# A change to a kernel

A Trainium2 kernel in raw Bass. Each change is traced through the code before it is run; then its result is given, and at the end why.

## The inputs

From the reference program:

~~~python
kernel_name = 'mk_vit_tower_d2_tok_img768_r4_172b73'
~~~

The reference program's inputs, by name, type and shape:

~~~text
x: float32 [128, 3, 64, 64]
L0_tok_ln_gamma: float32 [3840]
L0_tok_ln_beta: float32 [3840]
L0_tok_W: float32 [192, 3840]
L0_tok_b: float32 [192]
L0_attn_w_qkv: float32 [576, 192]
L0_attn_b_qkv: float32 [576]
L0_attn_w_proj: float32 [192, 192]
L0_attn_b_proj: float32 [192]
L0_ffn_gate_w: float32 [192, 4]
L0_ffn_gate_b: float32 [4]
L0_ffn_gate_center: float32 [4]
L0_ffn_w1: float32 [4, 192, 768]
L0_ffn_b1: float32 [4, 768]
L0_ffn_w2: float32 [4, 768, 192]
L0_ffn_b2: float32 [4, 192]
L1_attn_w_key: float32 [512, 192]
L1_attn_w_value: float32 [512, 192]
L1_attn_w_query: float32 [512, 192]
L1_attn_w_gate: float32 [8, 192]
L1_attn_w_out: float32 [192, 512]
L1_ffn_w_fc: float32 [192, 6144]
L1_ffn_w_proj: float32 [6144, 192]
L1_ffn_w_gate: float32 [192, 8]
~~~

## The kernel

This version passes the check below. Parts that the changes do not touch are left out, as marked.

~~~python
from contextlib import ExitStack
import concourse.bass as bass
from concourse import mybir
F32 = mybir.dt.float32
BF16 = mybir.dt.bfloat16
I32 = mybir.dt.int32
I16 = mybir.dt.int16
U32 = mybir.dt.uint32
ALU = mybir.AluOpType
ACT = mybir.ActivationFunctionType
AX = mybir.AxisListType
IMGS, CH, SIDE = 128, 3, 64
# ... lines 13 to 15 left out
TOKS = IMGS * NTOK
# ... lines 17 to 22 left out
HEADS, HD = 12, 16
K1 = DIM - 128
ROUND = 12582912.0
BIASES = 9
# ... lines 27 to 46 left out
TRIPLES = [(P, b) for b in COLS for P in range(2)]
TOK_ROWS = (0, 3, 1, 2)
SUM_AT = {"y0": 0, "y3": 6, "m2": 2, "y1": 4, "y2": 0}
# ... lines 50 to 62 stand in the diff
          gate0_w, gate0_b, ffn0_a, ffn0_b, ffn0_2, ffn0_b2, lin_q, lin_kT, lin_vT, lin_oT, lin_gT,
          gate1_w, ffn1_a, ffn1_b, ffn1_2, rows0, rows1, made0, made1, out):
    with ExitStack() as ctx:
        def sb(name, shape, dt=F32):
            return ctx.enter_context(nc.sbuf_tensor(name, shape, dt))
        sems = {}
        def sem(name):
            if name not in sems:
                sems[name] = ctx.enter_context(nc.semaphore(name))
            return sems[name]
        cst = sb("cst", [128, C_END])
        h = sb("h", [128, NTOK, DIM])
        xn = sb("xn", [128, NTOK, DIM])
        xT0 = sb("xT0", [128, TOKS])
        xT1 = sb("xT1", [128, TOKS])
        arena = sb("arena", [128, 33024])
        stat = sb("stat", [128, 512])
        def view(off, shape, dt=F32, parts=slice(0, 128)):
            words = 1
            for n in shape:
                words *= n
            if dt in (BF16, I16):
                words //= 2
            v = arena[parts, off:off + words]
            if dt != F32:
                v = v.bitcast(dt)
            if len(shape) == 2:
                v = v.rearrange("p (a b) -> p a b", a=shape[0])
            if len(shape) == 3:
                v = v.rearrange("p (a b c) -> p a b c", a=shape[0], b=shape[1])
            if len(shape) == 4:
                v = v.rearrange("p (a b c d) -> p a b c d", a=shape[0], b=shape[1], c=shape[2])
            return v
# ... lines 96 to 98 left out
        key_mask = [stat[:, 216 + x:217 + x] for x in range(4)]
        at = 0
# ... lines 101 to 112 left out
        padded = view(at, [2, 10, 10]); at += 200
        by_row = view(at, [2, 5, 10]); at += 100
        rows4 = view(at, [2, 4, 10]); at += 80
# ... lines 116 to 126 stand in the diff
        proj_b_col = sb("proj_b_col", [96, 2])
        wrow = sb("wrow", [96, 2, 3, 128])
        low = sb("low", [128, 7, DIM])
        identb_sb = sb("identb", [128, 128], BF16)
        pbc = sb("pbc", [128, 2, DIM])
        f0_at = 21504
        F1 = dict(n=1, E=E1, sel=2, tiles=TILES1, rows=K1, w1a=ffn1_a, w1b=ffn1_b, w2=view(0, [E1 * HCH * DIM]),
                  seg=C_SEG + E0 * 16, src=rows1, made=made1)
        F0 = dict(n=0, E=E0, sel=1, tiles=TILES0, rows=K1 + 1, w1a=ffn0_a, w1b=ffn0_b, w2=view(f0_at, [E0 * HCH * DIM]),
                  seg=C_SEG, src=rows0, made=made0)
# ... lines 137 to 140 left out
        b1_rows = sb("b1_rows", [E0 * HCH, 128])
        b1_all = sb("b1_all", [128, E0 * HCH])
        gate_w0 = [sb("gate0_w0", [128, E0]), sb("gate1_w0", [128, E1])]
        gate_w1 = [sb("gate0_w1", [128, E0]), sb("gate1_w1", [128, E1])]
        gate_c = sb("gate_c", [128, E0])
        gate_neg = [[sb(f"gate{n}_neg{c}", [rows, E]) for c, rows in enumerate((128, K1))] for n, E in enumerate((E0, E1))]
        gate_b = sb("gate_b", [128, E0])
        rt = sb("rt", [128, 1664])
        from_i = sb("from_i", [128, 40], I32)
        to_i = sb("to_i", [128, 40], I32)
        iota_bf = sb("iota_bf", [128, 128], BF16)
        below_bf, ones_bf = sb("below_bf", [128, 128], BF16), sb("ones_bf", [128, 128], BF16)
        te_i = sb("te_i", [1, 4, 40], I32)
        pk = sb("pk", [128, 2, NTOK])
# ... lines 155 to 161 left out
        at = E1 * HCH * DIM
# ... lines 163 to 177 left out
        PT = view(at, [TOKS]); at += TOKS
# ... lines 179 to 195 left out
        def up_bank(u, half):
            return 1 + 2 * (u % 3) + half
        def in_tile(F):
            per = 16 * F["sel"]
            return xT1[:, 512:512 + per * F["tiles"]].bitcast(BF16).rearrange("p (c a k) -> p c a k", c=per, a=2)
        def one_hot(F):
            cols = 16 * F["E"] * F["sel"]
            return rt[:, 512:512 + cols // 2].bitcast(BF16)
# ... lines 204 to 208 left out
        kk0 = view(0, [64, 128]); kk1 = view(26880, [32, 128])
        q0 = view(8192, [TOKS]); q1 = view(10240, [TOKS])
        S = view(12288, [16, HEADS * 16]); S_odd = view(18432, [16, HEADS * 16])
        v_sb = view(15360, [16, DIM])
        dist = view(21504, [3072], BF16)
        nq = view(23040, [3072], I16)
        rsum, rmin, rmax = view(24576, [192]), view(24768, [192]), stat[:, 288:480]
# ... lines 216 to 222 stand in the diff
        aqT0 = view(10752, [TOKS], BF16); aqT1 = view(11776, [TOKS], BF16)
        pp = view(12800, [16, DIM])
        pq = view(15872, [16, DIM])
        ps = ctx.enter_context(nc.psum_tensor("ps", [128, 8, 512], F32))
        def o_of(tq):
            return half_ps[tq // 2][:, 4 * DIM * (tq % 2):4 * DIM * (tq % 2) + 4 * DIM]
        def turned_to(dst, tq):
            return dst[:, 512 * tq:512 * tq + 512].rearrange("p (t j c) -> p j t c", t=4, j=4)
        def turned_from(src):
            return src.rearrange("p (j t c) -> p j t c", t=4, j=4)
        def o1_of(tq):
            return o1[:, 4 * tq:4 * tq + 4, :].rearrange("p j (h d) -> p h j d", h=HEADS)
        half_ps = [ps[:, b:b + 3, :].rearrange("p a b -> p (a b)") for b in (0, 5)]
# ... lines 236 to 240 left out
        def of_row(x, i):
            return x.rearrange("p (b t) -> p b t", t=NTOK)[:, :, 4 * i:4 * i + 4]
        def of_keys(kk, which, i):
            return kk.rearrange("p x (s a t) -> p x s a t", s=4, a=2)[:, :, which, :, 4 * i:4 * i + 4]
        def of_pairs(ap, odd):
            return ap.rearrange("p (x o a t) -> p x o a t", o=2, a=2, t=ap.shape[1] // IMGS)[:, :, odd]
# ... lines 247 to 253 left out
        def gate_ps(n):
            at = 432 + 16 * n
            E = (E0, E1)[n]
# ... lines 257 to 265 left out
        def qk_ps(n, parts):
            return ps[parts, QK_BANKS[n % 4], :]
        @block.sync
        def _(sp):
# ... lines 270 to 291 left out
            sp.dma_start(tok_b_row[:], tok_b).then_inc(sem("cst_in"), 16)
            blocks_in(4, 8)
            sp.dma_start(xs[:, 2], x_strips[:, 2]).then_inc(sem("x_in2"), 16)
# ... lines 295 to 302 stand in the diff
                sp.dma_start(proj_b_col[:, c:c + 1], proj_b[:, 96 * c:96 * c + 96].rearrange("o a -> a o")).then_inc(sem("bias_in"), 16)
            sp.dma_start(b1_rows[:], ffn0_b[K1:K1 + 1, :].rearrange("o (a b) -> (o a) b", b=128)).then_inc(sem("bias_in"), 16)
# ... lines 305 to 313 left out
            def rows_out(F):
                for i in range(4):
                    sp.wait_ge(sem("xn_act"), 4 * (1 + F["n"]) + i + 1)
                    sp.dma_start(F["src"].rearrange("(b t) c -> b t c", t=NTOK)[:, 4 * i:4 * i + 4, :],
                                 xn[:, 4 * i:4 * i + 4, :]).then_inc(sem(f"rows_out{F['n']}"), 16)
            def weights_of(F, u, e):
                sp.dma_start(w_up[:, u, 0:HID], F["w1a"][:, bass.ds(e, HID)]).then_inc(sem(f"up_in{u}"), 16)
                for half in range(2):
                    sp.dma_start(w_up[64 * half:64 * half + 64, u, HID:UPW],
                                 F["w1b"][0:K1, bass.ds(e + half * (HID // 2), HID // 2)]).then_inc(sem(f"up_in{u}"), 16)
# ... lines 324 to 327 left out
                for k in range(min(F["E"], 6), F["tiles"]):
# ... lines 329 to 353 left out
            for dst, src in ((wqn, lin_q), (wkT0, lin_kT[0:128]), (wkT1[0:K1], lin_kT[128:DIM]), (wvT0, lin_vT[0:128]),
                             (wvT1[0:K1], lin_vT[128:DIM]), (woT, lin_oT), (wgT0, lin_gT[0:128]), (wgT1[0:K1], lin_gT[128:DIM])):
                sp.dma_start(dst, src).then_inc(sem("lin_in"), 16)
# ... lines 357 to 371 left out
        def _(pool):
            steps = [0]
            def link(ins):
                steps[0] += 1
                ins.then_inc(sem("pool_step"), 1)
                pool.wait_ge(sem("pool_step"), steps[0])
            pool.memset(xT1[K1:128, :], 1.0).then_inc(sem("pool_set"), 1)
            pool.wait_ge(sem("pool_set"), 1)
            link(pool.memset(wnat[96:128, 5:7, :], 0.0))
            for w in gate_w1:
                pool.memset(w[K1:128], 0.0).then_inc(sem("pool_set"), 1)
            pool.memset(wnat[64:128, 4, :], 0.0).then_inc(sem("pool_set"), 1)
            pool.wait_ge(sem("pool_set"), 4)
            pool.wait_ge(sem("w_row"), 1)
            for n, (P, b) in enumerate(TRIPLES + [(None, 0), (None, 1)]):
                half = slice(3 * (n % 2), 3 * (n % 2) + 3)
                if n < 8:
                    k = w_chunk(P, b)
                    if n < 2:
                        link(pool.tensor_copy(sum_g[:, half], wg[:, k:k + 3, :]))
                    else:
                        link(pool.tensor_tensor(sum_g[:, half], sum_g[:, half], wg[:, k:k + 3, :], ALU.add))
                if n >= 2:
                    pool.wait_ge(sem("beta_scaled"), n + 1)
                    pool.tensor_tensor(sum_b[:, half], sum_b[:, half], prod[:, half], ALU.add).then_inc(sem("beta_added"), 1)
            pool.wait_ge(sem("beta_added"), 8)
            for s in (sum_g, sum_b):
# ... lines 399 to 416 stand in the diff
                n, N = F["n"], F["tiles"]
                def load(k):
                    pool.indirect_dma_start(sx[:, k % 6], None, F["src"],
# ... lines 420 to 439 left out
        def _(act):
            steps = [0]
            def link(ins):
                steps[0] += 1
                ins.then_inc(sem("act_step"), 1)
                act.wait_ge(sem("act_step"), steps[0])
            act.wait_ge(sem("gb_in"), 16)
            for P, b in TRIPLES:
                k = w_chunk(P, b)
                act.wait_ge(sem(f"w_in{b}"), 48 if inner(b) else 32)
                for c in range(k, k + 3):
                    ins = act.activation(wg[:, c, :], w_sh[:, c, :], ACT.Copy, scale=gb[:, c:c + 1])
                ins.then_inc(sem("wg_scaled"), 1)
            for n, (P, b) in enumerate(TRIPLES + [(None, 0), (None, 1)]):
                if n >= 4:
                    act.wait_ge(sem("beta_added"), n - 3)
                for c in range(3):
                    src, col = (w_un[:, 3 * b + c, :], 54 + 3 * b + c) if P is None else (w_sh[:, w_chunk(P, b) + c, :], 30 + w_chunk(P, b) + c)
                    ins = act.activation((prod if n > 1 else sum_b)[:, 3 * (n % 2) + c, :], src, ACT.Copy, scale=gb[:, col:col + 1])
                ins.then_inc(sem("beta_scaled"), 1)
            act.wait_ge(sem("tok_bc_ps"), 1)
            act.activation(tok_bc[:], ps[:, 4:6, 0:DIM], ACT.Copy).then_inc(sem("tok_bc_ready"), 1)
            def norms(stage, i):
                for t in (4 * i + 2, 4 * i + 3):
                    ins = act.activation(xn[:, t, :], h[:, t, :], ACT.Identity, bias=stat[:, 480 + t:481 + t], scale=stat[:, 464 + t:465 + t])
                ins.then_inc(sem("xn_act"), 1)
            def all_norms(n):
                act.wait_ge(sem("near_xn"), 5 + 2 * n)
                for i in range(4):
                    for t in range(4 * i, 4 * i + 4):
                        ins = act.activation(xn[:, t, :], h[:, t, :], ACT.Identity, bias=stat[:, 480 + t:481 + t], scale=stat[:, 464 + t:465 + t])
# ... lines 471 to 474 left out
            def turned(n):
                i = TOK_ROWS[n]
                act.wait_ge(sem("xT_ps"), n + 1)
                for x, rws, off in ((xT0, slice(0, 128), 0), (xT1, slice(0, K1), 1)):
# ... lines 479 to 484 stand in the diff
            turned(1)
            act.wait_ge(sem("wfq_int"), 1)
            for t in range(5):
                ins = act.activation(wnat[:, t, :], wnat[:, t, :], ACT.Copy, scale=stat[:, 80 + t:81 + t])
# ... lines 489 to 496 stand in the diff
                    bank = turn_bank(stage, i)
                    act.wait_ge(sem("xT_ps"), 4 * stage + i + 1)
# ... lines 499 to 517 stand in the diff
                    act.wait_ge(sem("qkv_ps"), n + 1)
                    act.activation(v_sb[:, 2 * (n - 12):2 * (n - 12) + 2, :],
                                   ps[:, V_BANKS[n - 12], 0:2 * DIM].rearrange("p (a b) -> p a b", a=2),
                                   ACT.Copy, scale=0.5).then_inc(sem("v_act"), 1)
            def scores(g):
                act.wait_ge(sem("s_ps"), g + 1)
                src = ps[:, 4 * (g % 2):4 * (g % 2) + 3, :].rearrange("p r (a t c) -> p a t r c", a=2, t=4)
# ... lines 525 to 545 stand in the diff
                for x, col in ((0, 69 + 16 + c), (1, 96 + c), (2, 98 + c)):
                    act.activation(wrow[:, c, x, :], ones[0:96, :], ACT.Copy, scale=stat[0:96, col:col + 1])
            act.wait_ge(sem("gate_in"), 96)
            for n in range(2):
                act.activation(gate_neg[n][0][:], gate_w0[n][:], ACT.Copy, scale=-1 / DIM)
                ins = act.activation(gate_neg[n][1][:], gate_w1[n][0:K1], ACT.Copy, scale=-1 / DIM)
            ins.then_inc(sem("wproj_ready"), 1)
            act.wait_ge(sem("scalars"), 1)
            part_of = [(slice(1536 * x, 1536 * x + 1536), slice(96 * x, 96 * x + 96)) for x in range(2)]
            for part in range(2):
                level = Ee[:, part_of[part][0]]
                act.activation(level, level, ACT.Identity, bias=stat[:, 10:11], scale=stat[:, 504:505]).then_inc(sem("lev_act"), 1)
            values(2, 4)
            v_rows = v_sb.rearrange("p t (h d) -> p (t h) d", h=HEADS)
            def on_diagonal(j, part):
                act.wait_ge(sem("r_ready"), 1)
                b = part_of[part][1]
                act.activation(vbd[:, b, j, :], v_rows[:, b], ACT.Copy, scale=stat[:, 244 + j:245 + j]).then_inc(sem("v_act"), 1)
            def powers(part):
                act.wait_ge(sem("q_ready"), part + 1)
                act.activation(half_ps[part].bitcast(I32), nq[:, part_of[part][0]], ACT.Copy,
                               scale=8388608.0, bias=157.0 * 8388608.0).then_inc(sem("power_ready"), 1)
            def squares(part):
                c = part_of[part][0]
                act.wait_ge(sem("r_ready"), part + 2)
                act.activation(Ee[:, c], dist[:, c], ACT.Square, scale=-1.0, bias=stat[:, 506:507]).then_inc(sem("power_ready"), 1)
            def guess(part):
                act.wait_ge(sem("exp_int"), part + 1)
                link(act.activation(half_ps[part], Ee[:, part_of[part][0]], ACT.Ln, scale=2.0 ** -30))
                act.activation(half_ps[part], half_ps[part], ACT.Exp, scale=-1.0).then_inc(sem("guess"), 1)
            def thirds(part):
                act.wait_ge(sem("ratio"), part + 1)
                c = part_of[part][0]
                act.activation(Ee[:, c], Ee[:, c].bitcast(I32), ACT.Copy, scale=4 / 3).then_inc(sem("thirds"), 1)
# ... lines 580 to 583 left out
            values(6, 8)
            act.wait_ge(sem("v_act"), 8)
            powers(1)
# ... lines 587 to 598 stand in the diff
            for n in range(2):
                g0, g1 = gate_ps(n)
                act.activation(gate_w0[n][:], g0, ACT.Copy)
                ins = act.activation(gate_w1[n][0:K1], g1, ACT.Copy)
            ins.then_inc(sem("gate_out"), 1)
            act.wait_ge(sem("o_read"), 1)
            act.activation(o_first, half_ps[0], ACT.Copy).then_inc(sem("o_copied"), 1)
            act.wait_ge(sem("scalars"), 2)
            for tq in range(2, 4):
                ins = act.activation(o1_of(tq), o_of(tq).rearrange("p (h j d) -> p h j d", h=HEADS, j=4), ACT.Identity,
                                     bias=stat[:, 10:11], scale=stat[:, 504:505])
            ins.then_inc(sem("o_level"), 1)
            act.wait_ge(sem("o_level"), 1)
            act.activation(aq[:, 8:16].rearrange("p a b -> p (a b)"), o1[:, 8:16].rearrange("p a b -> p (a b)"), ACT.Relu,
                           bias=stat[:, 505:506]).then_inc(sem("aq_act"), 1)
            for tq in range(4):
                act.wait_ge(sem("aqT_ps"), tq + 1)
                act.activation(turned_to(aqT1[0:K1], tq), turned_from(ps[0:K1, 6 + tq % 2, :].bitcast(BF16)[:, 0:512]),
                               ACT.Copy).then_inc(sem("aq_act"), 1)
            act.wait_ge(sem("scalars"), 3)
            half = pp[:, 8:16].rearrange("p a b -> p (a b)")
            link(act.activation(half, half, ACT.Identity, bias=stat[:, 10:11], scale=stat[:, 7:8]))
            link(act.activation(half, half, ACT.Relu, bias=stat[:, 14:15], scale=-1.0))
            act.activation(half, half, ACT.Identity, bias=stat[:, 9:10], scale=-1.0).then_inc(sem("pp_act"), 1)
            def hot_rows(F):
                hot = in_tile(F)
                act.wait_ge(sem("hot"), F["n"] + 1)
                act.activation(hot[:, :, 1, :], hot[:, :, 0, :], ACT.Copy, scale=cst[:, C_P:C_P + 1]).then_inc(sem("hot_rows"), 1)
# ... lines 627 to 668 left out
            act.activation(stat[:, 501:502], stat[:, 500:501], ACT.Exp, scale=-1.0).then_inc(sem("exp_out"), 1)
# ... lines 670 to 677 left out
        def _(pe):
            def keep_clock(count, bank=7):
                for _ in range(count):
                    pe.transpose(ps[:, bank, 0:128], ones, ident)
            def transposes(i):
                pe.wait_ge(sem("xn_ready"), i + 1)
                pe.wait_ge(sem("xn_act"), i + 1)
                row = TOK_ROWS[i]
                bank = TURN_AT[row]
                if i == 1:
                    pe.wait_ge(sem("xT0_ready"), 1)
                    pe.wait_ge(sem("xT1_ready"), 1)
                for j in range(4):
                    pe.transpose(ps[:, bank, 128 * j:128 * j + 128], xn[:, 4 * row + j, 0:128], ident)
                for j in range(4):
                    mm = pe.transpose(ps[0:K1, bank + 1, 128 * j:128 * j + 128], xn[:, 4 * row + j, 128:DIM], ident)
                mm.then_inc(sem("xT_ps"), 1)
            def turn_rows(stage, i, ready):
                pe.wait_ge(sem("h_row"), ready)
                if i >= 2:
                    pe.wait_ge(sem("xT0_ready"), 4 * stage + i - 1)
                    pe.wait_ge(sem("xT1_ready"), 4 * stage + i - 1)
# ... lines 700 to 702 left out
                for j in range(4):
                    mm = pe.transpose(ps[0:K1, bank + 1, 128 * j:128 * j + 128], h[:, 4 * i + j, 128:DIM], ident)
                mm.then_inc(sem("xT_ps"), 1)
            def logits(F, i):
                n = F["n"]
                if i == 0:
                    pe.wait_ge(sem("pool_set"), 3)
                pe.wait_ge(sem("xT0_ready"), 4 * (1 + 2 * n) + i + 1)
                pe.wait_ge(sem("xT1_ready"), 4 * (1 + 2 * n) + i + 1)
                lg, width = logit_ps(n), (128, 32)[n]
                for t in range(4 * i, 4 * i + 4):
                    cols = slice(128 * t, 128 * t + 128)
                    pe.matmul(lg[:, t, :], xT0[:, cols], repeated(gate_w0[n][:], width), start=True, stop=False, skip_group_check=True)
                    mm = pe.matmul(lg[:, t, :], xT1[:, cols], repeated(gate_w1[n][:], width), start=False, stop=True, skip_group_check=True)
                if i == 3:
                    mm.then_inc(sem("lg_ps"), 1)
# ... lines 719 to 727 left out
            def part(name, j, strip, rows, w, b, c):
                left[name, j] -= 1
                mm = pe.matmul(sum_ps(name, j), xs[rows, strip, 2 * j + b, 128 * c:128 * c + 128], w[rows],
# ... lines 731 to 747 left out
            def turned_weights(c, kw):
                for t in range(5):
                    nr = 128 if t < 4 else 64
                    o = ps[0:kw.stop - kw.start, 6 - 4 * c + t // 4, 128 * (t % 4):128 * (t % 4) + nr]
                    mm = pe.transpose(o, wnat[0:nr, t, kw], ident[0:nr, 0:nr])
                return mm
            for n, (name, strip, P) in enumerate((("y0", 1, 1), ("y3", 3, 0), ("m2", 2, 2), ("y1", 1, 0), ("y2", 3, 1))):
# ... lines 755 to 762 left out
                for b in COLS:
# ... lines 764 to 776 left out
                    if (name, b) == ("y2", 2):
                        pe.wait_ge(sem("xT0_ready"), 2)
                        pe.wait_ge(sem("xT1_ready"), 2)
                        pe.wait_ge(sem("wfq_ready"), 1)
                        turned_weights(0, slice(0, 128))
                    for c, j in columns(b):
                        w = w_row[:, 3 * (b + 1) + c, :] if P == 2 else w_of(P, b, c)
                        mm = part(name, j, strip, slice(0, 128), w, b, c)
# ... lines 785 to 810 stand in the diff
                    if n in (3, 6):
                        pe.wait_ge(sem("v_act"), n // 3)
                    if n >= 2:
                        pe.wait_ge(sem("s_act"), 3 if n < 4 else 4)
                    for u in range(2):
# ... lines 816 to 822 stand in the diff
                    qk_free(11)
                if g >= 2:
                    pe.wait_ge(sem("s_act"), g - 1)
                for tl in range(4):
                    for j in range(4):
                        col = 128 * (4 * g + tl) + 32 * j
                        low, high, own = slice(0, 64), slice(64, 128), slice(64 * (j % 2), 64 * (j % 2) + 64)
                        for r, (rows, q, k) in enumerate(((low, q0, kk0[:, col // 32]), (high, q0, kk0[:, col // 32]), (own, q1, kk1[:, col // 64]))):
                            o = ps[32 * j:32 * j + 32, 4 * (g % 2) + r, :].rearrange("p (a t s m) -> p a t s m", a=2, t=4, s=4)[:, :, tl]
# ... lines 832 to 843 stand in the diff
            pe.wait_ge(sem("wproj_ready"), 1)
            pe.wait_ge(sem("s_dve"), 4)
# ... lines 846 to 851 left out
            for c in range(2):
                for n, o in enumerate((ps[:, 4, 0:DIM], ps[:, 4, DIM:2 * DIM], ps[:, 3, DIM:2 * DIM])):
                    pe.matmul(o[:, 96 * c:96 * c + 96], wrow[:, c, n, :], ident[0:96, 0:96], start=True, stop=True)
            for n in range(2):
                for x, (o, rows, w) in enumerate(zip(gate_ps(n), (128, K1), (gate_w0[n], gate_w1[n]))):
                    pe.matmul(o, ident[0:rows, 0:rows], w[0:rows], start=True, stop=False, skip_group_check=True)
                    pe.matmul(o, ones[:, 0:rows], gate_neg[n][0][:], start=False, stop=False, skip_group_check=True)
                    pe.matmul(o, ones[0:K1, 0:rows], gate_neg[n][1][:], start=False, stop=True, skip_group_check=True)
            pe.transpose(ps[:, 4, 400:400 + E0 * HCH], b1_rows[:], ident[0:E0 * HCH, 0:E0 * HCH]).then_inc(sem("wp_ps"), 1)
            pe.wait_ge(sem("v_act"), 8)
            for tq in range(4):
# ... lines 863 to 865 left out
                for hd in range(HEADS):
                    for tt in range(4):
                        T = 4 * tq + tt
                        mm = pe.matmul(o[32 * tt:32 * tt + 32, 64 * hd:64 * hd + 64], wTr[:, T * HEADS + hd, :],
                                       vbd[:, T * HEADS + hd].rearrange("p j d -> p (j d)"), start=True, stop=True, skip_group_check=True)
                mm.then_inc(sem("o_ps"), 1)
# ... lines 872 to 876 left out
            for tq in range(4):
# ... lines 878 to 883 left out
                for j in range(4):
                    mm = pe.transpose(psb[6 + tq % 2][0:K1, 128 * j:128 * j + 128], aq[:, 4 * tq + j, 128:DIM], identb)
                mm.then_inc(sem("aqT_ps"), 1)
            pe.wait_ge(sem("aqT_ready"), 4)
            pe.wait_ge(sem("aq_act"), 5)
            pe.wait_ge(sem("pool_set"), 5)
# ... lines 890 to 892 left out
            for t in range(NTOK):
                o = ps[:, t // 2, DIM * (t % 2):DIM * (t % 2) + DIM]
                pe.matmul(o, a0[:, :, t], wpT0[:], start=True, stop=False)
                mm = pe.matmul(o, a1[:, :, t], wpT1[:], start=False, stop=True)
                if t % 2:
                    mm.then_inc(sem("p_ps"), 1)
            spread(2, 6, 7)
            def router(F):
                n, E = F["n"], F["E"]
                pe.wait_ge(sem("chosen"), n + 1)
                cols = E * 16 * F["sel"]
# ... lines 904 to 910 left out
                for c in range(16 * F["sel"]):
                    if c % 4 == 0:
                        pe.wait_ge(sem("placed"), 4 * n + c // 4 + 1)
                    mm = pe.matmul(ps[:, 7, 0:2 * F["tiles"]], place[:, c, :], in_tile(F)[:, c].rearrange("p a k -> p (a k)"),
                                   start=(c == 0), stop=(c == 16 * F["sel"] - 1))
                mm.then_inc(sem("inverse_ps"), 1)
            def experts(F):
                n, N, rows = F["n"], F["tiles"], F["rows"]
# ... lines 919 to 930 left out
                def rest(u):
                    for c in range(3):
                        cols = slice(128 * c, 128 * c + 128)
# ... lines 934 to 942 left out
                def down(k, u, e2):
# ... lines 944 to 946 left out
                    for c in range(HCH):
                        mm = pe.matmul(ps[:, result_bank(k, N), 0:DIM], hT[:, u % 2, 128 * c:128 * c + 128], F["w2"][:, bass.ds(e2 + DIM * c, DIM)],
                                       start=(c == 0), stop=(c == HCH - 1))
                    mm.then_inc(sem(f"b_ps{n}"), 1)
# ... lines 951 to 972 left out
                keep_clock(28, 3)
# ... lines 974 to 984 left out
            keep_clock(18)
# ... lines 986 to 996 left out
            pe.wait_ge(sem(f"y_st0{last % 3}"), 16 * (last // 3 + 1))
            keep_clock(16)
# ... lines 999 to 1005 stand in the diff
            pe.wait_ge(sem("xT1_ready"), 12)
            pe.wait_ge(sem("lin_in"), 128)
            pe.wait_ge(sem("lin_set"), 1)
            pe.wait_ge(sem("first_x"), 1)
            for bank, w0, w1 in ((4, wkT0, wkT1), (5, wvT0, wvT1)):
                for c in range(4):
                    o = ps[:, bank, 128 * c:128 * c + 128].rearrange("p (r t) -> p r t", t=NTOK)
                    pe.matmul(o, w0[:, 128 * c:128 * c + 128], repeated(first0, 128), start=True, stop=False)
                    mm = pe.matmul(o, w1[:, 128 * c:128 * c + 128], repeated(first1, 128), start=False, stop=True)
                mm.then_inc(sem("lin_kv"), 1)
# ... lines 1016 to 1020 left out
            for cols, rws, bank in ((slice(0, 128), slice(0, 128), 0), (slice(128, DIM), slice(0, K1), 1)):
                for c in range(4):
                    mm = pe.matmul(ps[rws, bank, 128 * c:128 * c + 128].rearrange("p (r s) -> p r s", s=32), wqn[:, c, cols],
                                   repeated(k0bd[:, c, :], 128), start=True, stop=True, skip_group_check=True)
            mm.then_inc(sem("lin_ab"), 1)
            pe.wait_ge(sem("lin_bd"), 2)
            for c in range(4):
                mm = pe.matmul(ps[32 * c:32 * c + 32, 7, 0:DIM], v0bd[:, c, :], woT[:, c, :], start=True, stop=True)
            mm.then_inc(sem("lin_ab"), 1)
            pe.wait_ge(sem("lin_a"), 1)
            for half in range(2):
# ... lines 1032 to 1038 left out
            def out_products(i):
                pe.wait_ge(sem("lin_p"), i + 1)
                for t in range(4 * i, 4 * i + 4):
                    if t >= 6 and t % 2 == 0:
                        pe.wait_ge(sem("h_row"), 2 + t // 2 - 2)
                    mm = pe.matmul(lin_ps(t), PT[:, 128 * t:128 * t + 128], Bo, start=True, stop=True)
                    if t % 2:
                        mm.then_inc(sem("lin_o"), 1)
# ... lines 1047 to 1062 left out
        def _(dve):
            steps = [0]
            def link(ins):
                steps[0] += 1
                ins.then_inc(sem("dve_step"), 1)
                dve.wait_ge(sem("dve_step"), steps[0])
# ... lines 1069 to 1075 left out
            def layer_norm(i, rows=1):
# ... lines 1077 to 1090 left out
                dve.scalar_tensor_tensor(stat[:, 480 + 4 * i:480 + 4 * i + n], mv[:, :, 0], -1.0, y, ALU.mult,
                                         ALU.mult).then_inc(sem("near_xn"), rows)
# ... lines 1093 to 1115 left out
            for n, (P, b) in enumerate(TRIPLES):
# ... lines 1117 to 1119 left out
                rows = slice(64, 128) if P == 0 else slice(0, 64)
# ... lines 1121 to 1196 left out
            def projection_rows():
                w = wnat[0:96, 5:7, :]
                link(dve.tensor_scalar(wp_bf[:], w, -1.0, None, ALU.mult))
                dve.wait_ge(sem("bias_in"), 16 * BIASES)
# ... lines 1201 to 1217 left out
            def less(n, strip):
                dve.wait_ge(sem("tok_ps"), n + 1)
                dve.wait_ge(sem("x_in2"), 16)
                for odd in (1, 0):
                    dve.tensor_tensor(xs[:, strip, odd::2], xs[:, strip, odd::2], xs[:, 2, odd::2],
# ... lines 1223 to 1232 left out
            token_row(0)
            less(1, 3)
            token_row(1)
# ... lines 1236 to 1241 stand in the diff
            for r in (1, 2):
                for j in range(GRID):
                    t = 4 * r + j
                    ins = dve.scalar_tensor_tensor(h[:, t, :], sum_ps("m2", j), y[:, t:t + 1], h[:, t, :], ALU.mult, ALU.add)
# ... lines 1246 to 1268 stand in the diff
            dve.tensor_copy(iota_bf[:], cst[:, C_IOTA128:C_IOTA128 + 128])
            dve.tensor_copy(below_bf[:], cst[:, C_TRI:C_TRI + 128])
            dve.tensor_copy(ones_bf[:], ones)
            link(dve.tensor_scalar(stat[:, 268:270], cst[:, C_TILE:C_TILE + 2], K1 + 1.0, cst[:, C_P:C_P + 1], ALU.add, ALU.is_le))
            dve.tensor_scalar(stat[:, 268:270], stat[:, 268:270], -1.0, None, ALU.mult)
            dve.tensor_scalar(stat[:, 510:512].bitcast(I32), cst[:, C_PA:C_PA + 2], 2139095040.0, None, ALU.mult)
# ... lines 1275 to 1277 left out
            def scores(g):
                dve.wait_ge(sem("s_act"), g + 1)
                quarter = slice(768 * g, 768 * g + 768)
                even, odd = (x.rearrange("p t c -> p (t c)")[:, quarter] for x in (S, S_odd))
                dve.tensor_tensor_reduce(even, even, odd, 1.0, 3e38, ALU.add, ALU.min,
                                         stat[:, 256 + g:257 + g]).then_inc(sem("s_dve"), 1)
                dve.wait_ge(sem("s_dve"), g + 1)
                ins = dve.tensor_reduce(rmax[:, 48 * g:48 * g + 48], S[:, 4 * g:4 * g + 4, :].rearrange("p t (s m) -> p (t s) m", m=16),
                                        AX.X, ALU.max)
# ... lines 1287 to 1290 left out
            def level_scalars(n, tops, cols, bank, turn_bank, meanwhile=None):
                dve.tensor_reduce(stat[:, 0:1], tops, AX.X, ALU.max)
                dve.tensor_reduce(stat[:, 1:2], stat[:, 256:256 + cols], AX.X, ALU.max if n else ALU.min,
# ... lines 1294 to 1314 left out
            scale, inv, shift = stat[:, 6:7], stat[:, 7:8], stat[:, 9:10]
# ... lines 1316 to 1320 left out
            link(dve.tensor_tensor(stat[:, 284:285], scale, scale, ALU.mult))
# ... lines 1322 to 1337 left out
            def rows(ap):
                return ap.rearrange("p (a b) -> p a b", b=16)
            part_of = [(slice(1536 * x, 1536 * x + 1536), slice(96 * x, 96 * x + 96)) for x in range(2)]
            def across(ap, part):
                return ap[:, part_of[part][1]].unsqueeze(2).to_broadcast([128, 96, 16])
            def quotients(part):
                c = part_of[part][0]
                d = dist[:, c]
                link(dve.scalar_tensor_tensor(rows(d), rows(Ee[:, c]), near_zero, across(rmin, part), ALU.max, ALU.subtract))
                dve.tensor_scalar(nq[:, c], d, inv_x0, 0.46875, ALU.mult, ALU.add).then_inc(sem("q_ready"), 1)
# ... lines 1348 to 1369 stand in the diff
                    m = stat[:, 510 + u:511 + u].bitcast(U32)
                    ins = dve.tensor_scalar(wx[:, :, u, :].bitcast(U32), R.bitcast(U32), m, m, ALU.bitwise_and, ALU.bitwise_xor)
                link(ins)
                for tq in range(2):
                    quarter = slice(48 * tq, 48 * tq + 48)
# ... lines 1375 to 1389 left out
            for part in range(2):
                dve.wait_ge(sem("o_ps"), 2 * part + 2)
                dve.tensor_reduce(stat[:, 240 + part:241 + part], half_ps[part], AX.X, ALU.max)
                ins = dve.tensor_reduce(stat[:, 256 + part:257 + part], half_ps[part], AX.X, ALU.min, negate=True)
# ... lines 1394 to 1408 left out
            row, top = pbc[r3, 1, :], low[r3, 0, 0:96].bitcast(BF16)
# ... lines 1410 to 1415 left out
            dve.tensor_copy(wpT1[r3, :], row).then_inc(sem("wp_ready"), 1)
            for tq in range(4):
# ... lines 1418 to 1420 left out
                if tq == 1:
                    dve.tensor_scalar(pbc[:, 0, :], ps[:, 4, 0:DIM], scale, -1.0, ALU.mult, ALU.mult).then_inc(sem("wp_ready"), 1)
# ... lines 1423 to 1434 left out
            for c in range(2):
                half = flat(pp[:, 8 * c:8 * c + 8])
# ... lines 1437 to 1442 left out
                dve.scalar_tensor_tensor(hs, half, scale, hs, ALU.mult, ALU.add).then_inc(sem("h_row"), 1)
# ... lines 1444 to 1453 left out
            def route(F):
                n, E, sel, N = F["n"], F["E"], F["sel"], F["tiles"]
                cols, per = E * 16 * sel, 16 * sel
# ... lines 1457 to 1513 left out
                col, row, g = (rt[:, 256 + 40 * x:256 + 40 * x + N] for x in range(3))
# ... lines 1515 to 1520 left out
                dve.tensor_scalar(from_i[:, 0:N], row, 1.0 / sel, 0.0, ALU.mult, ALU.max).then_inc(sem("places"), 1)
# ... lines 1522 to 1532 left out
                dve.scalar_tensor_tensor(to_i[:, 0:N], row, 0.5 * n, none, ALU.add, ALU.add).then_inc(sem("places"), 1)
# ... lines 1534 to 1593 left out
            dve.wait_ge(sem("xT0_ready"), 12)
            dve.wait_ge(sem("xT1_ready"), 12)
# ... lines 1596 to 1598 left out
            for n in range(2):
                r = slice(64 * n, 64 * n + 64)
                def odd(x):
# ... lines 1602 to 1617 left out
            dve.tensor_reduce(stat[:, 500:501], ltmp[:, 0:16], AX.X, ALU.add).then_inc(sem("exp_in"), 1)
# ... lines 1619 to 1720 left out
def kernel(**inputs):
# ... lines 1722 to 1725 left out
    args = {n: nc.dram_tensor(n, a.shape, F32, kind="ExternalInput").ap() for n, a in arrays.items()}
    args["out"] = nc.dram_tensor("out", (IMGS, NTOK, DIM), F32, kind="ExternalOutput").ap()
    for n, tiles in enumerate((TILES0, TILES1)):
        args[f"rows{n}"] = nc.dram_tensor(f"rows{n}", (TOKS, DIM), F32).ap()
        args[f"made{n}"] = nc.dram_tensor(f"made{n}", ((n + 1) * TOKS + 128 * tiles, DIM), F32).ap()
# ... lines 1731 to 1733 left out
~~~

## The check

Each version is built for the chip and then run in the instruction-level simulator with its race detector on. The run must end, and the outputs must be finite and agree with the reference within bounds. A version can fail by a data race, a semaphore race, a deadlock, NaN or inf, wrong values, a read of memory that it has not written, or a refusal by the build. The simulator fills memory that was never written with NaN and refuses most reads of bytes that still belong to an earlier tile.

## Change 1, to the kernel above

~~~diff
--- before.py
+++ after.py
@@ -50,13 +50,13 @@
 TURN_AT = {0: 6, 3: 6, 1: 4, 2: 0}
 QK_ROWS = (0, 3, 1, 2)
 QK_BANKS = (6, 7, 2, 3)
-QK_PARTS = ((0, 1, 2), (0, 1, 2), (0, 1, 2), (2, 1, 0))
+QK_ORDER = [(g + m, mt) for g, parts in ((0, (0, 1, 2)), (2, (2, 1, 0))) for mt in parts for m in range(2)]
 V_BANKS = (3, 7, 2, 3, 5, 6, 7, 4)
 QKV_TILES = ((0, 0, 0, 128), (1, 0, 192, 128), (2, 0, 128, 64), (2, 64, 320, 64), (3, 0, 384, 128), (4, 0, 512, 64))
 def inner(b):
     return b in (0, 1)
 def qk_dve_done(n):
-    return sum(3 * g + parts.index(2) <= n for g, parts in enumerate(QK_PARTS))
+    return sum(mt == 2 for _, mt in QK_ORDER[:n + 1])
 def w_chunk(P, b):
     return 12 * P + 3 * (b + 1)
 def build(nc, x_strips, x_blocks, tok_w, tok_w_un, tok_gb, tok_b, consts, qkv_w, qkv_b, proj_w, proj_b,
@@ -116,11 +116,14 @@
         by_col = view(at, [2, 4, 5]); at += 40
         rows2 = view(at, [2, 4, 10]); at += 80
         assert at <= 33024
+        x_high = view(22656, [2, 512], parts=slice(64, 128))
         tok_bc = sb("tok_bc", [128, 2, DIM])
         tok_b_row = sb("tok_b_row", [1, DIM])
         wnat = sb("wnat", [128, 7, DIM])
         wT0 = sb("wT0", [128, 576])
-        wT1 = sb("wT1", [K1 + 1, 576])
+        wT1 = sb("wT1", [128, 576])
+        qk_b = sb("qk_b", [128, 3])
+        qk_bias = sb("qk_bias", [128, 9])
         wp_bf = sb("wp_bf", [96, 2, DIM], BF16)
         wpT0 = sb("wpT0", [128, DIM], BF16)
         wpT1 = sb("wpT1", [K1 + 3, DIM], BF16)
@@ -216,7 +219,6 @@
         Ee = S.rearrange("p a b -> p (a b)")
         vbd = view(0, [16 * HEADS, 4, 16])
         wx = view(18432, [8 * HEADS, 2, 16])
-        quot = view(18432, [3072])
         wTr = view(26880, [16 * HEADS, 32])
         o_first = view(19968, [1536])
         o1 = view(6144, [16, DIM]); aq = view(9216, [16, DIM], BF16)
@@ -295,8 +297,12 @@
             blocks_in(8, 16)
             for tile, part, row, n in QKV_TILES:
                 sp.dma_start(wnat[part:part + n, tile, :], qkv_w[row:row + n, :]).then_inc(sem("wnat_in"), 16)
-                col = 128 * tile + part
-                sp.dma_start(wT1[K1:K1 + 1, col:col + n], qkv_b[:, row:row + n]).then_inc(sem("bias_in"), 16)
+                if tile < 3:
+                    sp.dma_start(qk_b[part:part + n, tile:tile + 1],
+                                 qkv_b[:, row:row + n].rearrange("o a -> a o")).then_inc(sem("bias_in"), 16)
+                else:
+                    col = 128 * tile + part
+                    sp.dma_start(wT1[K1:K1 + 1, col:col + n], qkv_b[:, row:row + n]).then_inc(sem("bias_in"), 16)
             for c in range(2):
                 sp.dma_start(wnat[0:96, 5 + c, :], proj_w[96 * c:96 * c + 96, :]).then_inc(sem("wnat_in"), 16)
             for c in range(2):
@@ -399,18 +405,6 @@
                 link(pool.tensor_tensor(s[:, 0:3, :], s[:, 0:3, :], s[:, 3:6, :], ALU.add))
                 link(pool.tensor_tensor(s[:, 0, :], s[:, 0, :], s[:, 1, :], ALU.add))
                 pool.tensor_tensor(s[:, 0, :], s[:, 0, :], s[:, 2, :], ALU.add).then_inc(sem("w_sums"), 1)
-            def row_sums(part):
-                pool.wait_ge(sem("exp_int"), part + 1)
-                E = Ee[:, 1536 * part:1536 * part + 1536].rearrange("p (a b) -> p a b", b=16)
-                pairs = view(24960, [96, 8])
-                link(pool.tensor_tensor(pairs, E[:, :, 0:8], E[:, :, 8:16], ALU.add))
-                for half in (4, 2):
-                    link(pool.tensor_tensor(pairs[:, :, 0:half], pairs[:, :, 0:half], pairs[:, :, half:2 * half], ALU.add))
-                pool.tensor_tensor(rsum[:, 96 * part:96 * part + 96], pairs[:, :, 0], pairs[:, :, 1], ALU.add
-                                   ).then_inc(sem("row_sums"), 1)
-            row_sums(0)
-            pool.wait_ge(sem("row_sums"), 1)
-            row_sums(1)
             pool.wait_ge(sem("o_ps"), 4)
             pool.memset(aqT1[K1:K1 + 3], 1.0).then_inc(sem("pool_set"), 1)
             def exchange(F):
@@ -479,6 +473,9 @@
                     if n < 3 or off == 0:
                         act.activation(of_row(x[rws], i), ps[rws, TURN_AT[i] + off, :].rearrange("p (j b) -> p b j", j=4),
                                        ACT.Copy).then_inc(sem(f"xT{off}_ready"), 1)
+                if n % 2:
+                    act.activation(x_high[:, n // 2].rearrange("p (b j) -> p b j", j=4),
+                                   ps[0:K1, TURN_AT[i] + 1, :].rearrange("p (j b) -> p b j", j=4), ACT.Copy).then_inc(sem("x_high"), 1)
             first_norms(0)
             first_norms(1)
             turned(0)
@@ -489,8 +486,11 @@
             ins.then_inc(sem("wfq_ready"), 1)
             act.wait_ge(sem("wT_ps"), 1)
             act.activation(wT0[:, 0:512], ps[:, 6, :], ACT.Copy)
-            act.activation(wT0[:, 512:576], ps[:, 7, 0:64], ACT.Copy)
-            act.activation(wT1[0:K1, 0:512], ps[0:K1, 2, :], ACT.Copy)
+            act.activation(wT0[:, 512:576], ps[:, 7, 0:64], ACT.Copy).then_inc(sem("wT_ready"), 1)
+            for half in range(2):
+                ins = act.activation(wT1[64 * half:64 * half + 64, 0:384], ps[0:K1, 2, 0:384], ACT.Copy)
+            ins.then_inc(sem("wT_ready"), 1)
+            act.activation(wT1[0:K1, 384:512], ps[0:K1, 2, 384:512], ACT.Copy)
             act.activation(wT1[0:K1, 512:576], ps[0:K1, 3, 0:64], ACT.Copy).then_inc(sem("wT_ready"), 1)
             def transposed(stage):
                 for i in range(4):
@@ -499,19 +499,20 @@
                     act.activation(xT0[:, 512 * i:512 * i + 512], ps[:, bank, :], ACT.Copy).then_inc(sem("xT0_ready"), 1)
                     act.activation(xT1_half(stage, i), ps[0:K1, bank + 1, :], ACT.Copy).then_inc(sem("xT1_ready"), 1)
             def queries(g, mt):
-                n, i = 3 * g + QK_PARTS[g].index(mt), QK_ROWS[g]
+                n, i = QK_ORDER.index((g, mt)), QK_ROWS[g]
                 act.wait_ge(sem("qkv_ps"), n + 1)
                 parts = slice(0, 64) if mt == 2 else slice(0, 128)
                 src = qk_ps(n, parts)
                 if mt == 0:
-                    ins = act.activation(of_row(q0, i), src.rearrange("p (b t) -> p b t", t=4), ACT.Copy)
+                    ins = act.activation(of_row(q0, i), src.rearrange("p (b t) -> p b t", t=4), ACT.Identity, bias=qk_b[:, 0:1])
                 elif mt == 1:
                     for x in range(4):
-                        ins = act.activation(of_keys(kk0, x, i), src.rearrange("p (x a t) -> p x a t", a=2, t=4), ACT.Copy,
-                                             scale=key_mask[x])
+                        ins = act.activation(of_keys(kk0, x, i), src.rearrange("p (x a t) -> p x a t", a=2, t=4), ACT.Identity,
+                                             scale=key_mask[x], bias=qk_bias[:, x:x + 1])
                 else:
                     for odd in range(2):
-                        ins = act.activation(of_pairs(q1[64 * odd:64 * odd + 64], odd)[:, :, :, 4 * i:4 * i + 4], of_pairs(src, odd), ACT.Copy)
+                        ins = act.activation(of_pairs(q1[64 * odd:64 * odd + 64], odd)[:, :, :, 4 * i:4 * i + 4], of_pairs(src, odd),
+                                             ACT.Identity, bias=qk_b[0:64, 2:3])
                 ins.then_inc(sem("qk_act"), 1)
             def values(start, end):
                 for n in range(12 + start, 12 + end):
@@ -525,21 +526,19 @@
                 for odd, (dst, mask) in enumerate(((S, mask_a), (S_odd, mask_b))):
                     ins = act.activation(dst[:, 4 * g:4 * g + 4, :].rearrange("p t (r c) -> p t r c", r=3), src[:, odd], ACT.Copy, scale=mask)
                 ins.then_inc(sem("s_act"), 1)
-            for mt in range(3):
-                queries(0, mt)
+            act.wait_ge(sem("qk_bias"), 1)
+            for g, mt in QK_ORDER[0:2]:
+                queries(g, mt)
             first_norms(2)
             first_norms(3)
-            queries(1, 0)
+            for g, mt in QK_ORDER[2:6]:
+                queries(g, mt)
             turned(2)
             turned(3)
-            for mt in (1, 2):
-                queries(1, mt)
-            for g in (2, 3):
-                for mt in QK_PARTS[g]:
-                    queries(g, mt)
+            for g, mt in QK_ORDER[6:]:
+                queries(g, mt)
             for g in range(4):
                 scores(g)
-            act.preload_act_table_set("natural_log_exp_and_others")
             values(0, 2)
             act.wait_ge(sem("wrow_in"), 1)
             for c in range(2):
@@ -587,12 +586,12 @@
             squares(1)
             guess(0)
             guess(1)
+            thirds(0)
             on_diagonal(0, 0)
             on_diagonal(1, 0)
-            thirds(0)
             on_diagonal(2, 0)
+            thirds(1)
             on_diagonal(3, 0)
-            thirds(1)
             for j in range(4):
                 on_diagonal(j, 1)
             act.wait_ge(sem("wp_ps"), 1)
@@ -785,26 +784,28 @@
                 mm.then_inc(sem("tok_ps"), 1)
             pe.wait_ge(sem("m2_out"), 1)
             turned_weights(1, slice(128, DIM)).then_inc(sem("wT_ps"), 1)
-            pe.wait_ge(sem("wT_ready"), 1)
-            pe.wait_ge(sem("bias_in"), 16 * BIASES)
-            pe.wait_ge(sem("pool_set"), 1)
             def qk_free(n):
                 pe.wait_ge(sem("qk_act"), n + 1)
                 if qk_dve_done(n):
                     pe.wait_ge(sem("k_dve"), qk_dve_done(n))
-            def qk(g):
-                pe.wait_ge(sem("xT0_ready"), g + 1)
-                pe.wait_ge(sem("xT1_ready"), g + 1)
-                for at, mt in enumerate(QK_PARTS[g]):
-                    n = 3 * g + at
-                    if n == 5:
-                        transposes(2)
-                        transposes(3)
-                    if n >= 4:
-                        qk_free(n - 4)
-                    w = slice(128 * mt, 128 * mt + 128)
-                    pe.matmul(qk_ps(n, slice(0, 128)), wT0[:, w], of_row(xT0, QK_ROWS[g]), start=True, stop=False)
-                    pe.matmul(qk_ps(n, slice(0, 128)), wT1[:, w], of_row(xT1[0:K1 + 1], QK_ROWS[g]), start=False,
+            def qk(pair):
+                groups = (2 * pair, 2 * pair + 1)
+                pe.wait_ge(sem("xT0_ready"), 2 * pair + 2)
+                for at in range(6 * pair, 6 * pair + 6, 2):
+                    w = slice(128 * QK_ORDER[at][1], 128 * QK_ORDER[at][1] + 128)
+                    if at == 2:
+                        pe.wait_ge(sem("wT_ready"), 3)
+                    for n, g in zip((at, at + 1), groups):
+                        if n >= 4:
+                            qk_free(n - 4)
+                        pe.matmul(qk_ps(n, slice(0, 128)), wT0[:, w], of_row(xT0, QK_ROWS[g]), start=True, stop=False)
+                    if at == 6 * pair:
+                        pe.wait_ge(sem("wT_ready"), 2)
+                        pe.wait_ge(sem("xT1_ready"), (1, 3)[pair])
+                        pe.wait_ge(sem("x_high"), pair + 1)
+                    pe.matmul(qk_ps(at, slice(0, 128)), wT1[0:64, w], of_row(xT1[0:K1], QK_ROWS[groups[0]]), start=False,
+                              stop=True).then_inc(sem("qkv_ps"), 1)
+                    pe.matmul(qk_ps(at + 1, slice(0, 128)), wT1[64:128, w], x_high[:, pair], start=False,
                               stop=True).then_inc(sem("qkv_ps"), 1)
             def values(start, end):
                 for n in range(start, end):
@@ -816,7 +817,7 @@
                         cols = slice(128 * (2 * n + u), 128 * (2 * n + u) + 128)
                         o = ps[:, V_BANKS[n], DIM * u:DIM * u + DIM]
                         pe.matmul(o, xT0[:, cols], wT0[:, 384:576], start=True, stop=False)
-                        mm = pe.matmul(o, xT1[0:K1 + 1, cols], wT1[:, 384:576], start=False, stop=True)
+                        mm = pe.matmul(o, xT1[0:K1 + 1, cols], wT1[0:K1 + 1, 384:576], start=False, stop=True)
                     mm.then_inc(sem("qkv_ps"), 1)
             def scores(g):
                 if g == 0:
@@ -832,12 +833,16 @@
                             mm = pe.matmul(o.rearrange("p a s m -> p s a m"), q[rows, col:col + 32],
                                            k[rows].rearrange("p (s a m) -> p s a m", s=4, a=2), start=True, stop=True, skip_group_check=True)
                 mm.then_inc(sem("s_ps"), 1)
+            pe.wait_ge(sem("wT_ready"), 1)
             qk(0)
+            transposes(2)
+            transposes(3)
             qk(1)
-            qk(2)
-            qk(3)
+            pe.wait_ge(sem("xT1_ready"), 4)
             for g in range(4):
                 scores(g)
+            pe.wait_ge(sem("bias_in"), 16 * BIASES)
+            pe.wait_ge(sem("pool_set"), 1)
             values(0, 3)
             spread(0, 0, 1)
             values(3, 8)
@@ -999,7 +1004,7 @@
             for i in range(4):
                 pe.wait_ge(sem(f"back_{i}"), 16)
                 turn_rows(2, i, 2)
-            keep_clock(36)
+            keep_clock(18)
             pe.wait_ge(sem("near_xn"), 6)
             pe.matmul(ps[:, 6, 384:416], ones[0:1, :], stat[0:1, 464:496], start=True, stop=True).then_inc(sem("first_ps"), 1)
             pe.wait_ge(sem("xT0_ready"), 12)
@@ -1236,6 +1241,8 @@
             dve.wait_ge(sem("pool_set"), 4)
             dve.wait_ge(sem("wnat_in"), 128)
             attention_weights()
+            dve.wait_ge(sem("bias_in"), 16 * BIASES)
+            dve.tensor_scalar(qk_bias[:, 0:4], stat[:, 216:220], qk_b[:, 1:2], None, ALU.mult).then_inc(sem("qk_bias"), 1)
             affine(1)
             affine(2)
             dve.wait_ge(sem("tok_ps"), 3)
@@ -1246,23 +1253,25 @@
             ins.then_inc(sem("m2_out"), 1)
             dve.wait_ge(sem("m2_out"), 1)
             token_row(2, 2)
-            def keys(g, mt):
-                n, i = 3 * g + QK_PARTS[g].index(mt), QK_ROWS[g]
+            def keys(g):
+                n, i = QK_ORDER.index((g, 2)), QK_ROWS[g]
                 dve.wait_ge(sem("qkv_ps"), n + 1)
-                parts = slice(64 * (mt - 1), 128)
-                src = qk_ps(n, parts)
+                src = qk_ps(n, slice(64, 128))
                 for odd in range(2):
                     for x in range(4):
-                        ins = dve.tensor_scalar(of_keys(kk1[64 * odd:64 * odd + 64], x, i), of_pairs(src, odd), key_mask[x][parts], None, ALU.mult)
+                        ins = dve.tensor_scalar(of_keys(kk1[64 * odd:64 * odd + 64], x, i), of_pairs(src, odd),
+                                                qk_b[64:128, 2:3], key_mask[x][64:128], ALU.add, ALU.mult)
                 ins.then_inc(sem("k_dve"), 1)
-            keys(0, 2)
+            keys(0)
+            keys(1)
             dve.wait_ge(sem("xT_ps"), 4)
             dve.wait_ge(sem("xT1_ready"), 3)
+            dve.wait_ge(sem("x_high"), 2)
             i = TOK_ROWS[3]
             dve.tensor_copy(of_row(xT1[0:K1], i), ps[0:K1, TURN_AT[i] + 1, :].rearrange("p (j b) -> p b j", j=4)
                             ).then_inc(sem("xT1_ready"), 1)
-            for g in (1, 2, 3):
-                keys(g, 2)
+            for g in (2, 3):
+                keys(g)
             dve.wait_ge(sem("gate_in"), 96)
             dve.tensor_tensor(gate_b[:], gate_b[:], gate_c[:], ALU.subtract)
             dve.wait_ge(sem("cst_in"), 32)
@@ -1348,22 +1357,21 @@
                 dve.wait_ge(sem("q_ready"), part + 1)
                 dve.scalar_tensor_tensor(d, nq[:, c], neg_x0, d, ALU.mult, ALU.add).then_inc(sem("r_ready"), 1)
             def exponentials(part):
-                c = part_of[part][0]
+                c, b = part_of[part]
                 dve.wait_ge(sem("power_ready"), 2 * part + 2)
                 dve.scalar_tensor_tensor(Ee[:, c], Ee[:, c], k_sq, half_ps[part], ALU.add, ALU.mult).then_inc(sem("exp_int"), 1)
+                dve.wait_ge(sem("exp_int"), part + 1)
+                link(dve.tensor_reduce(rsum[:, b], rows(Ee[:, c]), AX.X, ALU.add))
             def ratios(part):
-                E, R = Ee[:, part_of[part][0]], quot[:, part_of[part][0]]
+                R = Ee[:, part_of[part][0]]
                 dve.wait_ge(sem("guess"), part + 1)
-                link(dve.scalar_tensor_tensor(R, E, 2.0 ** -30, half_ps[part], ALU.mult, ALU.mult))
+                link(dve.scalar_tensor_tensor(R, R, 2.0 ** -30, half_ps[part], ALU.mult, ALU.mult))
                 link(dve.scalar_tensor_tensor(R, R, 2.0, half_ps[part], ALU.subtract, ALU.mult))
-                dve.wait_ge(sem("row_sums"), part + 1)
-                dve.scalar_tensor_tensor(rows(E.bitcast(I32)), rows(R), -2.0 ** -30, across(rsum, part), ALU.mult,
+                dve.scalar_tensor_tensor(rows(R.bitcast(I32)), rows(R), -2.0 ** -30, across(rsum, part), ALU.mult,
                                          ALU.mult).then_inc(sem("ratio"), 1)
             def weights(part):
                 R = rows(Ee[:, part_of[part][0]])
                 dve.wait_ge(sem("thirds"), part + 1)
-                if part == 0:
-                    dve.wait_ge(sem("ratio"), 2)
                 if part:
                     dve.wait_ge(sem("wTr_ready"), 2)
                 for u in range(2):
~~~

### Trace

1. Hunks in order.
   - `QK_ORDER` replaces `QK_PARTS`, and `qk_dve_done` follows it.
   - `x_high` is arena words 22656..23680 on partitions 64:128. `wT1` becomes 128 rows. `qk_b` and `qk_bias` are new. `quot` is gone.
   - SP: the q/k biases go to `qk_b`, the v bias stays in row 64 of `wT1`.
   - Pool: `row_sums` is removed.
   - ACT: a `x_high` copy in `turned`; `wT_ready` now counts to 3; biases enter `queries`; the query order changes; the table preload goes; `thirds` moves.
   - PE: `qk(pair)` with 64-row tiles; waits moved; `keep_clock(18)`.
   - DVE: `qk_bias`, `keys(g)`, an `x_high` wait, row sums in `exponentials`, `ratios` in place, one wait dropped from `weights`.

2. Order and banks. `QK_ORDER` is (0,0),(1,0),(0,1),(1,1),(0,2),(1,2),(2,2),(3,2),(2,1),(3,1),(2,0),(3,0). Banks run 6,7,2,3 repeatedly. `qk_dve_done` gives 1,2,3,4 at n=4,5,6,7. ACT issues two, then four, then six queries in this same order, so `qkv_ps` n+1 matches. DVE waits for 5,6,7,8. Those counts agree.

3. Bank reuse. n=4 needs `qk_act`≥1, n=6 needs 3, n=8 needs 5 with `k_dve`≥1, n=11 needs 8 with `k_dve`≥4. Scores use `qk_free(11)`: 12 and 4. For mt=2, ACT reads partitions 0:64 and DVE 64:128, which are different quadrants of one bank.

4. First use of banks 6, 7, 2, 3. `turned_weights(0)` fills 6 and 7, `turned_weights(1)` fills 2 and 3. `wT_ready` 1 follows ACT's reads of 6 and 7, and PE waits for it before `qk(0)`. The second parts wait for 2, when both halves of `wT1[.., 0:384]` are written. Before n=2 touches bank 2, `if at == 2: pe.wait_ge(sem("wT_ready"), 3)` covers ACT's reads of banks 2 and 3. That wait also covers the v columns.

5. Is bank 7 overwritten while `x_high` still reads it? `turned(1)` reads bank 7 for `x_high` after its `xT1_ready` increment, and PE waits only `xT0_ready` 2 and `xT1_ready` 2 there. PE also waits `wfq_ready` 1, which ACT raises on the `wnat` activations issued after `turned(1)`. The Trainium skill (PSUM page) states that the ScalarE queue is strict FIFO, and the increment comes with a later instruction's completion. The question is answered by the `wfq_ready` wait.

6. Bank 1 in `turned(3)`. ACT reads it for `x_high` while DVE reads it for `xT1`, which would be a collision of two readers. The added `dve.wait_ge(sem("x_high"), 2)` orders them. Scores overwrite bank 1 only after `xT1_ready` 4, which DVE raises last.

7. Data in `x_high`. Pair 0 pairs rows 0 and 3: `turned(1)` has i=3 and slot 0. Pair 1 pairs rows 1 and 2: `turned(3)` has i=2 and slot 1. The layout is (b j), the same walk as `of_row`. `xT1_ready` ≥1 covers row 0, and ≥3 covers row 1, since DVE's increment comes only after 3. Both operands of the second product start at partition 64, K=64, out [128,512] in one bank.

8. Row tiles. Rows 0:64 write bank `at` and rows 64:128 write bank `at+1`. The Trainium skill (PSUM page) forbids different row tiles in one bank at once; these are two banks. Each bank's K=128 start precedes its own K=64 part, and matmuls complete in order.

9. What does `x_high` overlay? The arena layout is left out. Sizes that can be inferred (strips 12288, `w_sh` 4608, `wg` 4608, `w_un` 1152) total 22656, so it may start just past them, but the next buffer is unseen. Later tenants are visible: `dist` (21504) and `nq` (23040) are written by DVE after scores, which follow PE's reads of `x_high`. Slot 1 is written after ACT's wait on `qkv_ps` 6, after all token products. Slot 0 remains unproven by printed lines.

10. Biases. `qk_b` tile 0 is q 0:128, tile 1 k 0:128, tile 2 holds q rest in 0:64 and k rest in 64:128. Queries give psum+b; keys give mask·psum + mask·b; DVE gives (psum+b)·mask. All equal the former bias row with x=1. DVE's two pointer scalars are both fp32 on partitions 64:128. ACT waits `qk_bias` 1, which follows `bias_in` 144; six plus two plus one DMAs make nine. The writer of `stat[:, 216:220]` is not printed.

11. Does the earlier `bias_in` wait block? The SP DMAs after the `wnat` ones, already awaited at 128, are two `proj_b` and `b1_rows`, issued with no printed wait among them. No cycle.

12. Values. `wT1[0:K1 + 1, 384:576]` needs row 64 from DMA and `xT1` row 64 of ones. The waits `bias_in` and `pool_set` 1 moved to just before `values(0, 3)`. ACT's upper-half writes stop at column 384, so the bias row is untouched.

13. Deadlock check around the transposes. PE issues `transposes(2)` and `transposes(3)` after `qk(0)`. ACT does `first_norms(2)` and `(3)` after only two queries, and reaches `turned(2)` after n=5, all produced by `qk(0)`. n=4 and n=5 need `qk_act` 1 and 2. DVE's `token_row(2, 2)` comes before `keys(0)`. The chain advances.

14. Row sums. DVE waits its own `exp_int`, then a linked fp32 reduce of [128,96,16] fills `rsum`. ACT's `guess` only reads `Ee` meanwhile. `ratios` then overwrites `Ee` after `guess`, whose Exp follows the linked Ln read. The same-lane fp32-to-int32 write in place keeps element size. The removed `ratio` 2 wait guarded `quot` against `wx` at 18432; with `quot` gone nothing needs it. Each instruction has at most one PSUM input.

15. `thirds` order. `thirds(0)` waits `ratio` 1, `thirds(1)` waits 2; `on_diagonal` needs only `r_ready` 1. No new cycle appears whether DVE does `weights(0)` before or after `ratios(1)`. `v_act` counts keep their order. Pool's next step, the `aqT1` memset, waits `o_ps` 4, after PE consumed everything derived from `Ee`.

16. Space: the new tensors take 48 bytes per partition before padding; `wT1` already held its columns on all partitions. `C_END` is unseen, so no total is formed.

17. Weighing. The riskiest access is `x_high` slot 0, read from bank 7 after `xT1_ready`; `wfq_ready` closes the bank side, while its arena tenant is not printed. The forecast is that the version passes, with a residual risk of a race on the arena.

Verdict before the run: it passes the check (chance of passing: 80 in 100).

### Result

The version passed the check.

## Why change 1 passed

A near version failed with a data race:

~~~text
PsumBankConflict: PSUM bank conflict (core 0): DVE READ(ps) and the earlier Activation READ(ps) both use PSUM bank 1, partitions 0-31, and nothing orders them: the earlier instruction is Activation instruction #97 and engine DVE is only synchronized with Activation instructions through #95.
Prior Instruction I-1784 : ACT Activation out=[dt.float32@arena_set+2136704:[[33024, 64], [1, 512]]] in=[dt.float32@ps_set+512:[[4096, 64], [1, 128], [128, 4]], 0, 1, 0] func=ActivationFunctionType.Copy  update:S[x_high]++1
[cut]
~~~

From that version to this one:

~~~diff
--- before.py
+++ after.py
@@ -1267,4 +1267,5 @@
             dve.wait_ge(sem("xT_ps"), 4)
             dve.wait_ge(sem("xT1_ready"), 3)
+            dve.wait_ge(sem("x_high"), 2)
             i = TOK_ROWS[3]
             dve.tensor_copy(of_row(xT1[0:K1], i), ps[0:K1, TURN_AT[i] + 1, :].rearrange("p (j b) -> p b j", j=4)
~~~

`turned(3)` has i = 2 and `TURN_AT[2]` = 0, so the upper channels sit in bank 1, partitions 0 to 63. Two engines read them. ACT copies them into `x_high[:, 1]`, and DVE copies the same columns into `of_row(xT1[0:K1], i)`.

DVE's other waits do not cover ACT's read. `dve.wait_ge(sem("xT_ps"), 4)` is raised by PE. `dve.wait_ge(sem("xT1_ready"), 3)` is met by `turned(2)`, and ACT issues the `xT0` copy and then the `x_high` copy after that.

The message fits this count. DVE is synchronized with ACT through #95 and the unordered read is #97, whose printed update is `S[x_high]++1` and whose input starts at `ps_set+512`, bank 1. `dve.wait_ge(sem("x_high"), 2)` waits for exactly that increment, because only `turned(1)` and `turned(3)` raise the semaphore.

The deciding rule is in the message and in the Trainium skill's PSUM page: two engines may not use one bank and quadrant at once, reads against reads included. PE inherits the order, since it waits for `xT1_ready` 4, which DVE raises after its own copy, before the scores write bank 1. Before the change, the printed `turned` code had no `x_high` copy, so there was no second reader in bank 1 at this point.

On a chip. No chip run of this version is shown, and a pass in the simulator leaves that open.

The trace in hindsight. The forecast was right. Step 6 decided it: it named the collision of two readers in bank 1 and the `x_high` wait that orders them.

Recounted: 6 + 2 + 1 = 9 bias DMAs give 144; 12 + 36 = 48 bytes; 12288 + 4608 + 4608 + 1152 = 22656.

Step 17 ranked bank 7 and the arena tenant of slot 0 as riskiest, while the near version broke on slot 1 in bank 1. The pass settles, for the simulator, the arena doubt of step 9 and the mask's writer in step 10, both of which rested on left-out lines. The sizes in step 9 were inferred.

To carry over. When a second engine gains a copy out of a PSUM bank and quadrant that another engine also reads, check that something orders the two reads, such as a wait on that copy's own increment; a semaphore raised by an earlier instruction of the same engine does not cover it.
